# Final node projection batched by group of five nodes, with its transposed features kept in the retired edge-feature buffers, and a new order of two PE steps in the stage-1 loop

A Trainium2 kernel in raw Bass, reviewed for correctness before it was run.

## The reference

~~~python
import numpy as np
import jax
import jax.numpy as jnp
def _softmax(x, axis=-1):
    return jax.nn.softmax(x, axis=axis)
def _gelu(x):
    return jax.nn.gelu(x, approximate=True)
def _silu(x):
    return jax.nn.silu(x)
def _sigmoid(x):
    return jax.nn.sigmoid(x)
def _layernorm(x, axis=-1, eps=1e-05):
    m = jnp.mean(x, axis=axis, keepdims=True)
    v = jnp.var(x, axis=axis, keepdims=True)
    return (x - m) / jnp.sqrt(v + eps)
def _scatter_add(tgt, idx, src, axis=0):
    return tgt.at[idx].add(src)
def _segment_sum(src, seg, n):
    return jax.ops.segment_sum(src, seg, n)
kernel_name = 'mk_gnn_resnorm_d2_gnn_r32_dec835'
def setup_inputs(seed: int=0):
    np.random.seed(seed)
    _w = jnp.asarray
    def _rec_inputs():
        import jax
        import jax.numpy as jnp
        _gk = jax.random.key(seed)
        x = -0.000202 + 1 * jax.random.normal(jax.random.fold_in(_gk, 1), (3125, 64), jnp.float32)
        src = jax.random.randint(jax.random.fold_in(_gk, 2), (100000,), 0, 3125, jnp.int32)
        dst = jax.random.randint(jax.random.fold_in(_gk, 3), (100000,), 0, 3125, jnp.int32)
        _o = jnp.argsort(dst, stable=True)
        src = src[_o]
        dst = dst[_o]
        edge_attr_16 = -0.00010739 + 0.99994 * jax.random.normal(jax.random.fold_in(_gk, 12), (100000, 16), jnp.float32)
        edge_attr_32 = -8.62073e-06 + 0.999901 * jax.random.normal(jax.random.fold_in(_gk, 13), (100000, 32), jnp.float32)
        edge_type_3 = jax.random.randint(jax.random.fold_in(_gk, 14), (100000,), 0, 3, jnp.int32)
        node_type_2 = jax.random.randint(jax.random.fold_in(_gk, 15), (3125,), 0, 2, jnp.int32)
        return (x, src, dst, edge_attr_16, edge_attr_32, edge_type_3, node_type_2)
    x, src, dst, edge_attr_16, edge_attr_32, edge_type_3, node_type_2 = _rec_inputs()
    def _L0_gnn_setup():
        import jax, jax.numpy as jnp
        import numpy as np
        N, M = (3125, 25000)
        F_IN, F_E, H = (64, 16, 64)
        T_NODE, T_EDGE = (2, 3)
        HEAD_DIM = 16.0
        def _node_proj(x, W, b, node_type):
            p = jnp.einsum('nf,tfh->tnh', x, W) + b[:, None, :]
            return jnp.take_along_axis(p, node_type[None, :, None], axis=0)[0]
        key = jax.random.key(seed)
        ks = jax.random.split(key, 16)
        inp = {'x': jax.random.normal(ks[0], (N, F_IN), jnp.float32), 'edge_feat': jax.random.normal(ks[1], (M, F_E), jnp.float32), 'node_type': jax.random.randint(ks[2], (N,), 0, T_NODE, jnp.int32), 'edge_src': jax.random.randint(ks[3], (M,), 0, N, jnp.int32), 'edge_dst': jax.random.randint(ks[4], (M,), 0, N, jnp.int32), 'edge_type': jax.random.randint(ks[5], (M,), 0, T_EDGE, jnp.int32)}
        s_n = 1.0 / np.sqrt(F_IN)
        s_e = 1.0 / np.sqrt(F_E)
        for i, name in enumerate(['W1', 'W2', 'W3', 'W4']):
            inp[name] = jax.random.normal(ks[6 + i], (T_NODE, F_IN, H), jnp.float32) * s_n
            inp['b' + name[1]] = jax.random.normal(ks[10 + i], (T_NODE, H), jnp.float32) * 0.01
        inp['W5'] = jax.random.normal(ks[14], (T_EDGE, F_E, H), jnp.float32) * s_e
        inp['b5'] = jax.random.normal(ks[15], (T_EDGE, H), jnp.float32) * 0.01
        return inp
    _L0_gnn_all = _L0_gnn_setup()
    _L0_gnn_in = {k: v for k, v in _L0_gnn_all.items() if k in ('W1', 'b1', 'W2', 'b2', 'W3', 'b3', 'W4', 'b4', 'W5', 'b5')}
    del _L0_gnn_all
    def _L1_gnn_setup():
        import jax, jax.numpy as jnp
        import numpy as np
        N_NODES = 3125
        N_EDGES = 31250
        D_NODE = 64
        D_EDGE = 32
        D_OUT = 64
        EPS = 1e-07
        BETA = 1.0
        key = jax.random.key(seed)
        ks = jax.random.split(key, 6)
        node_feats = jax.random.normal(ks[0], (N_NODES, D_NODE), dtype=jnp.float32)
        edge_feats = jax.random.normal(ks[1], (N_EDGES, D_EDGE), dtype=jnp.float32)
        src = jax.random.randint(ks[2], (N_EDGES,), 0, N_NODES, dtype=jnp.int32)
        dst = jax.random.randint(ks[3], (N_EDGES,), 0, N_NODES, dtype=jnp.int32)
        We = jax.random.normal(ks[4], (D_EDGE, D_OUT), dtype=jnp.float32) / np.sqrt(D_EDGE)
        be = jnp.zeros((D_OUT,), dtype=jnp.float32)
        Wm = jax.random.normal(ks[5], (D_NODE, D_OUT), dtype=jnp.float32) / np.sqrt(D_NODE)
        bm = jnp.zeros((D_OUT,), dtype=jnp.float32)
        return {'node_feats': node_feats, 'edge_feats': edge_feats, 'src': src, 'dst': dst, 'We': We, 'be': be, 'Wm': Wm, 'bm': bm}
    _L1_gnn_all = _L1_gnn_setup()
    _L1_gnn_in = {k: v for k, v in _L1_gnn_all.items() if k in ('We', 'be', 'Wm', 'bm')}
    del _L1_gnn_all
    return {'x': x, 'src': src, 'dst': dst, 'edge_attr_16': edge_attr_16, 'edge_attr_32': edge_attr_32, 'edge_type_3': edge_type_3, 'node_type_2': node_type_2, 'L0_gnn_W1': _L0_gnn_in['W1'], 'L0_gnn_b1': _L0_gnn_in['b1'], 'L0_gnn_W2': _L0_gnn_in['W2'], 'L0_gnn_b2': _L0_gnn_in['b2'], 'L0_gnn_W3': _L0_gnn_in['W3'], 'L0_gnn_b3': _L0_gnn_in['b3'], 'L0_gnn_W4': _L0_gnn_in['W4'], 'L0_gnn_b4': _L0_gnn_in['b4'], 'L0_gnn_W5': _L0_gnn_in['W5'], 'L0_gnn_b5': _L0_gnn_in['b5'], 'L1_gnn_We': _L1_gnn_in['We'], 'L1_gnn_be': _L1_gnn_in['be'], 'L1_gnn_Wm': _L1_gnn_in['Wm'], 'L1_gnn_bm': _L1_gnn_in['bm']}
def reference(x, src, dst, edge_attr_16, edge_attr_32, edge_type_3, node_type_2, L0_gnn_W1, L0_gnn_b1, L0_gnn_W2, L0_gnn_b2, L0_gnn_W3, L0_gnn_b3, L0_gnn_W4, L0_gnn_b4, L0_gnn_W5, L0_gnn_b5, L1_gnn_We, L1_gnn_be, L1_gnn_Wm, L1_gnn_bm):
    import jax
    import jax.numpy as jnp
    def _L0_gnn_ref(x, edge_feat, W1, b1, W2, b2, W3, b3, W4, b4, W5, b5, node_type, edge_src, edge_dst, edge_type):
        import jax, jax.numpy as jnp
        import numpy as np
        N, M = (3125, 25000)
        F_IN, F_E, H = (64, 16, 64)
        T_NODE, T_EDGE = (2, 3)
        HEAD_DIM = 16.0
        def _node_proj(x, W, b, node_type):
            p = jnp.einsum('nf,tfh->tnh', x, W) + b[:, None, :]
            return jnp.take_along_axis(p, node_type[None, :, None], axis=0)[0]
        n = x.shape[0]
        h1 = _node_proj(x, W1, b1, node_type)
        h2 = _node_proj(x, W2, b2, node_type)
        h3 = _node_proj(x, W3, b3, node_type)
        h4 = _node_proj(x, W4, b4, node_type)
        w5e = jnp.einsum('mf,mfh->mh', edge_feat, W5[edge_type]) + b5[edge_type]
        num = jnp.sum(h3[edge_dst] * (h4[edge_src] + w5e), axis=-1)
        score = jax.nn.softmax((num / jnp.sqrt(HEAD_DIM))[:, None], axis=-1)[:, 0]
        msg = score[:, None] * (h2[edge_src] + w5e)
        out = h1 + jax.ops.segment_sum(msg, edge_dst, num_segments=n)
        return out
    def _L1_gnn_ref(node_feats, edge_feats, src, dst, We, be, Wm, bm):
        import jax, jax.numpy as jnp
        import numpy as np
        N_NODES = 3125
        N_EDGES = 31250
        D_NODE = 64
        D_EDGE = 32
        D_OUT = 64
        EPS = 1e-07
        BETA = 1.0
        n = node_feats.shape[0]
        m = node_feats[src] + (edge_feats @ We + be)
        m = jax.nn.relu(m) + EPS
        z = m * BETA
        zmax = jax.ops.segment_max(z, dst, num_segments=n)
        ez = jnp.exp(z - zmax[dst])
        denom = jax.ops.segment_sum(ez, dst, num_segments=n)
        a = ez / denom[dst]
        agg = jax.ops.segment_sum(m * a, dst, num_segments=n)
        feats = node_feats + agg
        return feats @ Wm + bm
    x = _layernorm(x + _L0_gnn_ref(x, edge_attr_16, L0_gnn_W1, L0_gnn_b1, L0_gnn_W2, L0_gnn_b2, L0_gnn_W3, L0_gnn_b3, L0_gnn_W4, L0_gnn_b4, L0_gnn_W5, L0_gnn_b5, node_type_2, src, dst, edge_type_3), axis=-1)
    x = _layernorm(x + _L1_gnn_ref(x, edge_attr_32, src, dst, L1_gnn_We, L1_gnn_be, L1_gnn_Wm, L1_gnn_bm), axis=-1)
    return x
_drawn_inputs = setup_inputs
def setup_inputs(seed=0):
    import zlib
    import numpy as np
    out = dict(_drawn_inputs(seed))
    spreads = {'L1_gnn_be': (0.0, 0.1), 'L1_gnn_bm': (0.0, 0.1)}
    factors = {'L0_gnn_b1': 53.308}
    for name, (base, spread) in spreads.items():
        noise = np.random.default_rng([zlib.crc32(name.encode()), seed]).standard_normal(out[name].shape)
        drawn = base * np.exp(spread * noise) if base else spread * noise
        out[name] = jnp.asarray(drawn.astype(out[name].dtype))
    for name, factor in factors.items():
        out[name] = (out[name] * factor).astype(out[name].dtype)
    return out
~~~

## The kernel before

This version passed the check below.

Parts that the change does not touch are left out, as marked.

~~~python
import concourse.bass as bass
from concourse import mybir
from contextlib import ExitStack
N_NODES = 3125
N_EDGES = 100000
C = 64
F0, F1 = 16, 32
T_EDGE = 3
P = 128
NP = 125
NT = N_NODES // NP
CH = 512
TILES = CH // P
CHUNKS = 2 * -(-N_EDGES // (4 * CH))
HALF = CHUNKS * CH
EP = 2 * HALF
ROW = 256
ROWS = EP // ROW
PER_P = EP // P
CUT_ROW = 2 * (HALF - 1)
DUMP = EP
EPS = 1e-7
LN_EPS = 1e-5
GROUPS = 5
GT = NT // GROUPS
NT_DVE = 8
RING = 8
AHEAD = 5
ZEROS = 28
ZEROS_EARLY = 10
WHOLE = NP // 16 * 16
BIG = 1e30
EACH = CHUNKS // 2
PAIRS = EACH
SPLIT = 2
KT = (NT + SPLIT - 1) // SPLIT
KHALF = (KT + 1) // 2
PE_J = TILES - 1
PE_EDGES = 2 * P
PAIR_EDGES = 2 * PE_EDGES
RING1 = 4
SLOTS = 4
FEATS1 = 4
ROUND = float(2 ** 23)
def gnn_program(nc, t, out):
    f32, bf16, f16, i32 = mybir.dt.float32, mybir.dt.bfloat16, mybir.dt.float16, mybir.dt.int32
    ALU, ACT, AX = mybir.AluOpType, mybir.ActivationFunctionType, mybir.AxisListType
    ctx = ExitStack()
    with ctx:
        def sb(name, shape, dt=f32):
            return ctx.enter_context(nc.sbuf_tensor(name, shape, dt))
        def pb(name, cols):
            return ctx.enter_context(nc.psum_tensor(name, [P, cols], f32))
        def sem(name):
            return ctx.enter_context(nc.semaphore(name))
        def sems(name):
            return [sem(f"{name}_{s}") for s in range(2)]
        def scratch(name, shape, dt=f32):
            return nc.dram_tensor(name, shape, dt).ap()
# ... lines 60 to 92 left out
        H = H_all[0:NP, :, :]
# ... lines 94 to 139 left out
        feat = [sb(f"feat{s}", [P, CH]) for s in range(2)]
        featm = [sb(f"featm{s}", [P, CH]) for s in range(2)]
        keep = [sb(f"keep{s}", [P, CH], bf16) for s in range(2)]
        inj = [sb(f"inj{s}", [P, TILES, 2 * C]) for s in range(2)]
# ... lines 144 to 165 left out
        slot_rows = msg[0][:, :].bitcast(f16)[0:CHUNKS, 0:2 * PE_EDGES]
        slots, parts = ([zeros[:, :].bitcast(f16)[:, b * PAIR_EDGES:(b + 1) * PAIR_EDGES] for b in at]
                        for at in (range(SLOTS), range(SLOTS, SLOTS + 2)))
        hot = [b[0:NP, :].bitcast(bf16).rearrange("p (k e) -> p k e", k=KT) for b in (late_all, edge_lists)]
        table = [ntype_all[:, :].bitcast(bf16)[:, q * 2 * KT * C:(q + 1) * 2 * KT * C].rearrange("p (i c) -> p i c", c=C)
                 for q in range(3)]
        feat1 = feat + featm
        relu = relu + [prod[0][:, :]]
        own = [b[:, :, :].rearrange("p j c -> p (j c)") for b in inj]
        acc, x1 = (typed[0][0:NP, a, :, :] for a in range(2))
        got0_all = typed[1][:, 0, :, :]
        got0, across = got0_all[0:NP, :, :], typed[1][0:NP, 1, :, :]
        far_part = typed[1][0:NP, :, :, :].rearrange("p a i c -> p (a i c)").rearrange("p (i q c) -> p i q c", q=2, c=C)
        sq, centred = H[:, :, 2 * C:3 * C], H[:, :, 3 * C:4 * C]
        cut0 = sb("cut0", [NP, C])
        mean = sb("mean", [NP, NT])
        var = sb("var", [NP, NT])
        std = sb("std", [NP, NT])
        rstd = sb("rstd", [NP, NT])
        got1 = H[:, :, 0:2 * C].rearrange("p i (q c) -> p i q c", q=2)
        cut1 = sb("cut1", [NP, 2, C])
        mx = sb("mx", [NP, 2, C])
        mm = sb("mm", [NP, C])
        dmx = sb("dmx", [NP, 2, C])
        wgt = sb("wgt", [NP, 2, C])
        featsT = [sb(f"featsT{s}", [C + 1, NP]) for s in range(2)]
        wide = [pb(f"wide{s}", 2 * CH) for s in range(2)]
        bank = [pb(f"bank{b}", CH) for b in range(4)]
        q2 = [w[:, 0:CH] for w in wide]
        q4 = [w[:, CH:2 * CH] for w in wide]
        p_inj, p_num, p_prob, p_out0 = bank
        p_m, p_decay, p_out1 = bank[0:3], bank[3], wide[0]
        p_hot = [wide[1][:, s * CH:(s + 1) * CH] for s in range(2)]
        s_const, s_nodes, s_edges = sem("s_const"), sem("s_nodes"), sem("s_edges")
        s_wzero, s_weights, s_ones = sem("s_wzero"), sem("s_weights"), sem("s_ones")
        s_keys, s_iota, s_zeros = sem("s_keys"), sem("s_iota"), sem("s_zeros")
        s_half, s_signs = sem("s_half"), sem("s_signs")
        s_typed, s_proj, s_sel = sem("s_typed"), sem("s_proj"), sem("s_sel")
        s_h24, s_h3, s_rowlists, s_lists = sem("s_h24"), sem("s_h3"), sem("s_rowlists"), sem("s_lists")
        s_row_i, s_end, s_shift = sem("s_row_i"), sem("s_end"), sem("s_shift")
        s_first_i, s_last_i, s_injzero, s_inj = sem("s_first_i"), sem("s_last_i"), sem("s_injzero"), sem("s_inj")
# ... lines 207 to 218 left out
        s_cut, s_square, s_squared, s_var, s_sqrt, s_x1, s_x1_out = (sem("s_cut"), sem("s_square"), sem("s_squared"),
                                                                      sem("s_var"), sem("s_sqrt"), sem("s_x1"), sem("s_x1_out"))
        s_got = [sem(f"s_got_{g}") for g in range(GROUPS)]
        z_ready, relu_ready = sems("z_ready"), sems("relu_ready")
        first_ready, before_ready, y_ready, own_relu = sems("first_ready"), sems("before_ready"), sems("y_ready"), sems("own_relu")
# ... lines 224 to 232 left out
        s_mb, s_maxwide, s_maxps, s_dmx, s_wgt = (sem("s_mb"), sem("s_maxwide"),
                                                                  sem("s_maxps"), sem("s_dmx"), sem("s_wgt"))
        s_feats, s_fT, s_fTsb, s_y = sem("s_feats"), sem("s_fT"), sem("s_fTsb"), sem("s_y")
        block = ctx.enter_context(nc.Block())
        def chunk_of(c):
            return (c % 2, c // 2, c) if 0 <= c < CHUNKS else None
        def steps(step, before, after):
# ... lines 240 to 247 left out
        def _(sp):
# ... lines 249 to 255 left out
            sp.dma_start(idx[:, 0:RING, :], all_idx[:, 0:RING, :]).then_inc(s_idx[0], 16)
            sp.dma_start(ident[:, :], t["ident"]).then_inc(s_const, 16)
            sp.dma_start(half_sum[:, :], t["half_sum"]).then_inc(s_const, 16)
            sp.dma_start(type_of_row[:, :], t["type_of_row"]).then_inc(s_const, 16)
            sp.dma_start(x_sb[:, :, :], t["x"].rearrange("(p i) c -> p i c", i=NT)).then_inc(s_const, 16)
            sp.wait_ge(s_wzero, 2)
            for h in range(2):
# ... lines 263 to 266 left out
                sp.dma_start(we[b + F1:b + F1 + 1, b:b + C], t["be"]).then_inc(s_weights, 16)
            sp.dma_start(wm[0:C, :], t["Wm"]).then_inc(s_weights, 16)
            sp.dma_start(wm[C:C + 1, :], t["bm"]).then_inc(s_weights, 16)
            flat = d_inj[0:EP, :].rearrange("(z p r) c -> z p (r c)", z=ZEROS, p=P)
            sp.wait_ge(s_zeros, 1)
# ... lines 272 to 281 left out
            def load_features0(s, r, of_edge):
                wait(sp, masked[s], r)
                for h in range(2):
                    sp.dma_start(types[s][h * C:(h + 1) * C, :],
                                 d_type[:, bass.ds(of_edge[h], CH)].to_broadcast([C, CH])).then_inc(feat_in[s], 16)
                    sp.dma_start(feat[s][h * C:h * C + T_EDGE * F0, :],
                                 t["ea16x3T"][:, bass.ds(of_edge[h], CH)]).then_inc(feat_in[s], 16)
            def load_keep(s, r, of_edge):
                wait(sp, keep_copied[s], r)
                wait(sp, h3_ready[s], r)
                for h in range(2):
                    sp.dma_start(keep[s][h * C:(h + 1) * C, :],
                                 d_keep[:, bass.ds(of_edge[h], CH)].to_broadcast([C, CH])).then_inc(keep_in[s], 16)
            def load_inj(s, r, of_inj):
                wait(sp, injT[s], r)
                sp.dma_start(inj[s][:, :, :], d_inj[bass.ds(of_inj, 2 * CH), :]
                             .rearrange("(p j h) c -> p j (h c)", j=TILES, h=2)).then_inc(inj_in[s], 16)
            def halves(c):
                return [c * CH, c * CH + HALF]
            sp.wait_ge(s_lists, 48)
            sp.wait_ge(s_ones, 5)
            for c in range(2):
                load_features0(c, 0, halves(c))
                load_keep(c, 0, halves(c))
            sp.wait_ge(s_h24, 32)
            for z in range(ZEROS_EARLY, ZEROS):
                sp.dma_start(flat[z], zeros[:, :]).then_inc(s_injzero, 16)
            sp.wait_ge(s_fix, 16)
            sp.wait_ge(s_inj, 16 * NT)
            sp.dma_start(d_inj[1:2, :], fix[0:1, :]).then_inc(s_fixed, 16)
            sp.wait_ge(s_fixed, 16)
            for c in range(2):
                load_inj(c, 0, c * (2 * CH))
            for c in range(2, CHUNKS):
                s, r = c % 2, c // 2
                load_features0(s, r, halves(c))
# ... lines 318 to 352 left out
            for c in range(2):
                load_pen(c, 0, halves(c))
            for g in range(GROUPS):
                sp.wait_ge(s_x1, g + 1)
                sp.dma_start(d_x1.rearrange("(p i) c -> p i c", i=NT)[:, g * GT:(g + 1) * GT, :],
                             x1[:, g * GT:(g + 1) * GT, :]).then_inc(s_x1_out, 16)
            for c in range(CHUNKS):
                if c % 2 == 0 and c // 2 + SLOTS < PAIRS:
# ... lines 361 to 368 left out
                sp.wait_ge(stored[s], 16 * 2 * EACH)
            sp.dma_start(cut1[:, :, :], d_run1[CUT_ROW:CUT_ROW + 1, :].rearrange("a (q c) -> a q c", q=2).to_broadcast([NP, 2, C])).then_inc(s_cut, 16)
            for g in range(GROUPS):
                sp.wait_ge(s_x1, GROUPS + g + 1)
                sp.dma_start(out.rearrange("(p i) c -> p i c", i=NT)[:, g * GT:(g + 1) * GT, :],
                             x1[:, g * GT:(g + 1) * GT, :]).then_inc(s_x1_out, 16)
            sp.wait_ge(s_x1_out, 2 * 16 * GROUPS)
        @block.gpsimd
        def _(pool):
            pool.iota(node_i[:, :], pattern=[[1, NT]], base=0, channel_multiplier=NT).then_inc(s_iota, 1)
            pool.iota(lane_i[:, :], pattern=[[0, 1]], base=0, channel_multiplier=HALF).then_inc(s_iota, 1)
            pool.iota(slot_i[:, :], pattern=[[1, KT]], base=0, channel_multiplier=KT).then_inc(s_iota, 1)
            pool.memset(w5[:, :], 0.0).then_inc(s_wzero, 1)
            pool.memset(we[:, :], 0.0).then_inc(s_wzero, 1)
            for s in range(2):
                pool.memset(featsT[s][:, :], 1.0).then_inc(s_ones, 1)
                pool.memset(feat[s][:, :], 1.0).then_inc(s_ones, 1)
            pool.memset(ones[:, :], 1.0).then_inc(s_ones, 1)
            pool.wait_ge(s_row_i, 1)
            for i in range(NT):
                pool.indirect_dma_start(out=found_all[:, i, :], out_offset=None, in_=t["dst"],
                                        in_offset=bass.IndirectOffsetOnAxis(ap=row_i[:, i:i + 1], axis=0)).then_inc(s_got[i // GT], 16)
            def gather0(c):
                if c in (0, RING):
                    pool.wait_ge(s_idx[c // RING], 16)
                if c == 2:
                    pool.wait_ge(s_end, 1)
                if c >= RING:
                    pool.wait_ge(q2_ready[c % 2], (c - RING) // 2 + 1)
                for j in range(2 * TILES):
                    pool.indirect_dma_start(out=ring[c % RING][:, j % TILES, j // TILES, :], out_offset=None, in_=d_h24,
                                            in_offset=bass.IndirectOffsetOnAxis(ap=idx[:, c, j:j + 1], axis=0)).then_inc(got_rows[c % RING], 16)
            def gather1(c):
                if c >= RING1:
                    pool.wait_ge(z_ready[c % 2], (c - RING1) // 2 + 1)
                for h in range(2):
                    for j in range(PE_J):
                        at = h * TILES + j
                        pool.indirect_dma_start(out=rows1[c % RING1][:, j, h, :], out_offset=None, in_=d_x1,
                                                in_offset=bass.IndirectOffsetOnAxis(ap=idx[:, c, at:at + 1], axis=0)).then_inc(got_rows[c % RING1], 16)
            pool.wait_ge(s_h24, 32)
            for c in range(AHEAD):
# ... lines 411 to 424 left out
            for i in range(NT):
                pool.indirect_dma_start(out=got0_all[:, i, :], out_offset=None, in_=d_run0,
                                        in_offset=bass.IndirectOffsetOnAxis(ap=last_i[:, i:i + 1], axis=0)).then_inc(s_got[i // GT], 16)
            pool.wait_ge(s_x1_out, 16 * GROUPS)
            for c in range(CHUNKS):
                gather1(c)
# ... lines 431 to 438 left out
            for i in range(NT):
                pool.indirect_dma_start(out=H_all[:, i, 0:2 * C], out_offset=None, in_=d_run1,
                                        in_offset=bass.IndirectOffsetOnAxis(ap=last_i[:, i:i + 1], axis=0)).then_inc(s_got[i // GT], 16)
        @block.scalar
        def _(act):
# ... lines 444 to 455 left out
            for i in range(NT):
                act.wait_ge(s_proj, i + 1)
                act.activation(H[:, i, :], bank[i % 4][0:NP, 0:4 * C], ACT.Copy).then_inc(s_sel, 1)
            act.wait_ge(s_sel, NT)
            act.dma_start(d_h3.rearrange("(p i) c -> p i c", i=NT), H[:, :, 3 * C:4 * C]).then_inc(s_h3, 16)
            act.wait_ge(s_columnsT, 1)
            act.activation(slot_rows, bank[3][0:CHUNKS, 0:2 * PE_EDGES], ACT.Copy).then_inc(s_slot_rows, 1)
            act.wait_ge(s_slot_rows, 1)
            for q, rows in enumerate((d_slot, d_part)):
# ... lines 465 to 470 left out
            def widen(s, r, c):
                act.wait_ge(prob_ready[s], r + 1)
                wait(act, probT[s], r)
                act.activation(prob_wide[s][:, :, :, :], prob[s][:, :, :, :].to_broadcast([P, TILES, 2, C]),
                               ACT.Copy).then_inc(wide_ready[s], 1)
            def copies(s, r, c):
                act.wait_ge(keep_in[s], 32 * (r + 1))
                wait(act, run_ready[s], r)
                act.activation(keep_late[s][:, :], keep[s][:, :], ACT.Copy).then_inc(keep_copied[s], 1)
                act.wait_ge(q2_ready[s], r + 1)
                wait(act, msg_ready[s], r)
                act.activation(q2_sb[s][:, :], q2[s], ACT.Copy).then_inc(q2_copied[s], 1)
            def store0(s, r, c):
                act.wait_ge(runT[s], r + 1)
                wait(act, stored[s], 16 * r)
                act.activation(stage0[s][:, :, :].rearrange("p j c -> p (j c)"), p_out0[:, :], ACT.Copy).then_inc(staged[s], 1)
                act.wait_ge(staged[s], r + 1)
                act.dma_start(d_run0[bass.ds(2 * CH * c, 2 * CH), :].rearrange("(p j h) c -> p j (h c)", j=TILES, h=2),
# ... lines 489 to 494 left out
            def square_and_root(g, first):
                act.wait_ge(s_square, first + g + 1)
                act.activation(sq[:, g * GT:(g + 1) * GT, :], centred[:, g * GT:(g + 1) * GT, :], ACT.Square).then_inc(s_squared, 1)
                act.wait_ge(s_var, first + g + 1)
                act.activation(std[:, g * GT:(g + 1) * GT], var[:, g * GT:(g + 1) * GT], ACT.Sqrt).then_inc(s_sqrt, 1)
            for g in range(GROUPS):
                square_and_root(g, 0)
            act.wait_ge(s_x1, GROUPS)
            act.activation(table[0][:, 0:NT, :], x1, ACT.Copy).then_inc(s_rounded, 1)
            act.wait_ge(s_left, 1)
            act.activation(table[1][:, 0:NT, :], across, ACT.Copy).then_inc(s_rounded, 1)
            def messages(s, r, c):
                act.wait_ge(z_ready[s], r + 1)
# ... lines 508 to 528 left out
            def store1(s, r, c):
                act.wait_ge(stored[s], 16 * (EACH + r))
                for q in range(2):
                    act.wait_ge(runT[s], EACH + 2 * r + q + 1)
                    act.activation(stage1[s][:, :, :, q, :], p_out1[:, q * CH:(q + 1) * CH].rearrange("p (j h c) -> p j h c", j=TILES, h=2),
                                   ACT.Copy).then_inc(staged[s], 1)
                act.wait_ge(staged[s], EACH + 2 * r + 2)
                act.dma_start(d_run1[bass.ds(2 * CH * c, 2 * CH), :].rearrange("(p j h) c -> p (j h c)", j=TILES, h=2),
                              stage1[s][:, :, :, :, :].rearrange("p j h q c -> p (j h q c)")).then_inc(stored[s], 16)
            for c in range(-2, CHUNKS + 1):
                if 0 <= c < CHUNKS:
                    for work in (decays, store_max, decay):
                        work(*chunk_of(c))
                if c >= 1:
                    store1(*chunk_of(c - 1))
                if c + 2 < CHUNKS:
                    messages(*chunk_of(c + 2))
            act.wait_ge(s_dmx, 1)
            act.activation(wgt[:, :, :], dmx[:, :, :], ACT.Exp).then_inc(s_wgt, 1)
            for g in range(GROUPS):
                for i in range(g * GT, (g + 1) * GT):
                    act.wait_ge(s_fT, i + 1)
                    if i >= 2:
                        act.wait_ge(s_y, i - 1)
                    act.activation(featsT[i % 2][0:C, :], bank[i % 2][0:C, 0:NP], ACT.Copy).then_inc(s_fTsb, 1)
                square_and_root(g, GROUPS)
        @block.tensor
        def _(pe):
            pe.wait_ge(s_nodes, 16 * 8)
            pe.wait_ge(s_typed, 2)
            for i in range(NT):
                if i >= 4:
                    pe.wait_ge(s_sel, i - 3)
                for k in range(2):
                    ins = pe.matmul(bank[i % 4][0:NP, 0:4 * C], x_typed[k][:, i:N_NODES:NT], w_nodes[:, k, :],
                                    start=(k == 0), stop=(k == 1))
                ins.then_inc(s_proj, 1)
            pe.wait_ge(s_sel, NT)
            pe.wait_ge(s_ones, 5)
            pe.wait_ge(s_mbcol, 1)
            pe.wait_ge(s_const, 16 * 4)
            pe.wait_ge(s_columns, 1)
            for q in range(4):
                ins = pe.matmul(bank[3][0:CHUNKS, q * P:(q + 1) * P], columns[:, q // 2, q % 2, :], ident[:, :], is_transpose=True,
                                start=True, stop=True)
            ins.then_inc(s_columnsT, 1)
            pe.matmul(bank[2][0:C, 0:1], ones[:, :], mb_col[:, :], start=True, stop=True).then_inc(s_mbps, 1)
            pe.wait_ge(s_weights, 16 * 10)
            pe.wait_ge(s_mb_i, 1)
            def project0(s, r, c):
                pe.wait_ge(masked[s], r + 1)
                wait(pe, prod_ready[s], r)
                pe.matmul(q4[s], w5[:, :], featm[s][:, :], start=True, stop=True)
                pe.wait_ge(got_rows[c % RING], 16 * 2 * TILES * (c // RING + 1))
                rows = [ring[c % RING][:, j, :, :].rearrange("p h c -> p (h c)") for j in range(TILES)]
                for j in range(TILES):
                    ins = pe.matmul(q4[s][:, j:CH:TILES], rows[j][:, 1:4 * C:2], ident[:, :], is_transpose=True,
                                    start=False, stop=True, skip_group_check=True)
                ins.then_inc(q4_ready[s], 1)
                wait(pe, q2_copied[s], r)
                pe.matmul(q2[s], w5[:, :], featm[s][:, :], start=True, stop=True)
                for j in range(TILES):
                    ins = pe.matmul(q2[s][:, j:CH:TILES], rows[j][:, 0:4 * C:2], ident[:, :], is_transpose=True,
                                    start=False, stop=True, skip_group_check=True)
                ins.then_inc(q2_ready[s], 1)
                pe.wait_ge(inj_in[s], 16 * (r + 1))
                if c > 0:
                    pe.wait_ge(h3_ready[1 - s], r + s)
                for j in range(TILES):
                    ins = pe.matmul(p_inj[:, j:CH:TILES], inj[s][:, j, :], ident[:, :], is_transpose=True,
                                    start=True, stop=True)
                ins.then_inc(injT[s], 1)
            def numerator(s, r, c):
# ... lines 602 to 604 left out
                for j in range(TILES):
                    ins = pe.matmul(p_num[:, 2 * j:2 * j + 2], prod[s][:, j:CH:TILES], half_sum[:, :], start=True, stop=True)
                ins.then_inc(num_ready[s], 1)
            def turn_prob(s, r, c):
# ... lines 609 to 611 left out
                for j in range(TILES):
                    ins = pe.matmul(p_prob[:, j:CH:TILES], prob_wide[s][:, j, :, :].rearrange("p h c -> p (h c)"), ident[:, :],
                                    is_transpose=True, start=True, stop=True)
                ins.then_inc(probT[s], 1)
            def turn_run(s, r, c):
# ... lines 617 to 621 left out
                for j in range(TILES):
                    ins = pe.matmul(p_out0[:, j * P:(j + 1) * P], run[s][:, j:CH:TILES], ident[:, :], is_transpose=True,
                                    start=True, stop=True)
                ins.then_inc(runT[s], 1)
            def step0(chunk):
# ... lines 627 to 629 left out
            steps(step0, 1, 2)
            def project1(s, r, c):
                pe.wait_ge(feat1_in[c % FEATS1], feat1_base[c % FEATS1] + 32 * (c // FEATS1 + 1))
                if c >= 3:
                    pe.wait_ge(mexp_ready[1 - s], (c - 3) // 2 + 1)
                pe.matmul(p_m[c % 3][:, :], we[:, :], feat1[c % FEATS1][:, :], start=True, stop=True)
                pe.wait_ge(got_rows[c % RING1], rows_of_stage0(c % RING1) + 16 * 2 * PE_J * (c // RING1 + 1))
                for j in range(PE_J):
                    pe.matmul(p_m[c % 3][:, j:CH:TILES], rows1[c % RING1][:, j, :, :].rearrange("p h c -> p (h c)"), ident[:, :],
                              is_transpose=True, start=False, stop=True, skip_group_check=True)
                u = c // 2
                pe.wait_ge(own_ready[u % 2], u // 2 + 1)
                for h in range(2):
                    at = s * PE_EDGES + h * P
                    ins = pe.matmul(p_m[c % 3][:, PE_J:CH:TILES], merge[:, h, :], own[u % 2][:, at:at + P],
                                    start=False, stop=True, skip_group_check=True)
                ins.then_inc(z_ready[s], 1)
            def pick(u, half):
# ... lines 648 to 651 left out
                for k in range(half * KHALF, KT if half else KHALF):
                    for q in range(3):
                        ins = pe.matmul(p_hot[s], table[q][:, SPLIT * k:SPLIT * (k + 1), :].rearrange("p b c -> p (b c)"), hot[s][:, k, :],
                                        start=(k == 0 and q == 0), stop=(k == KT - 1 and q == 2), skip_group_check=True)
                if half:
                    ins.then_inc(picked[s], 1)
            def turn1(s, r, c):
                for q, (src, ready) in enumerate(((run_s[s], s_run[s]), (run_n[s], n_run[s]))):
                    pe.wait_ge(ready, r + 1)
                    if c > 0:
                        pe.wait_ge(staged[1 - s], EACH + 2 * (r + s) - 1 + q)
                    for j in range(TILES):
                        ins = pe.matmul(p_out1[:, q * CH + j * P:q * CH + (j + 1) * P], src[:, j:CH:TILES], ident[:, :],
                                        is_transpose=True, start=True, stop=True)
                    ins.then_inc(runT[s], 1)
            pe.wait_ge(s_left, 2)
            for half in range(2):
                pick(0, half)
            for c in range(-2, CHUNKS + 1):
                if c + 2 < CHUNKS:
                    project1(*chunk_of(c + 2))
                u, half = (c + 4) // 2, c % 2
                if u < PAIRS:
                    pick(u, half)
                if c >= 1:
                    turn1(*chunk_of(c - 1))
            pe.wait_ge(s_maxwide, 1)
            for b in range(2):
                ins = pe.matmul(bank[2][0:NP, b * C:(b + 1) * C], max_ab_wide[:, b, :], ident[0:C, 0:C],
                                start=True, stop=True)
            ins.then_inc(s_maxps, 1)
            for i in range(NT):
                g = i // GT
                pe.wait_ge(s_feats, g + 1)
                if i >= 2:
                    pe.wait_ge(s_fTsb, i - 1)
                pe.matmul(bank[i % 2][0:C, 0:NP], acc[:, i, :], ident[0:NP, 0:NP], is_transpose=True,
                          start=True, stop=True).then_inc(s_fT, 1)
                if g >= 2:
                    pe.wait_ge(s_square, GROUPS + g - 1)
                at = slice(i % GT * C, (i % GT + 1) * C)
                pe.matmul(wide[g % 2][0:NP, at], ident[0:NP, 0:NP], x1[:, i, :], start=True, stop=True)
                pe.wait_ge(s_fTsb, i + 1)
                pe.matmul(wide[g % 2][0:NP, at], featsT[i % 2][:, :], wm[:, :], start=False, stop=True,
                          skip_group_check=True).then_inc(s_y, 1)
        @block.vector
        def _(dve):
            linked = [0]
            def then(ins):
                linked[0] += 1
                ins.then_inc(s_vec, 1)
                dve.wait_ge(s_vec, linked[0])
            def nodes_of(ap):
                return ap.unsqueeze(2).to_broadcast([NP, ap.shape[1], C])
            def channels_of(ap, tiles=NT):
                return ap.unsqueeze(1).to_broadcast([NP, tiles, C])
            def edge_row(edge):
                then(dve.tensor_scalar(in_row[:, :], edge[:, :], float(HALF), float(1 - 2 * HALF), ALU.is_ge, ALU.mult))
                then(dve.scalar_tensor_tensor(tmp_n[:, :], edge[:, :], 2.0, in_row[:, :], ALU.mult, ALU.add))
            dve.memset(zeros[:, :], 0.0).then_inc(s_zeros, 1)
# ... lines 712 to 757 left out
            for i in range(NT):
                dve.wait_ge(s_got[i // GT], 16 * GT)
                ins = dve.tensor_scalar(le[i % 4][:, 0:ROW], found[:, i, :], node[:, i:i + 1], 0.0, ALU.is_le, ALU.add,
                                        accum_out=in_row[:, i:i + 1])
# ... lines 762 to 781 left out
            dve.wait_ge(s_mbps, 1)
            dve.tensor_tensor(mb_i[:, :], bank[2][0:C, 0:1], lane[:, :], ALU.add).then_inc(s_mb_i, 1)
            for s in range(2):
                dve.memset(h3d[s][:, :], 0.0)
# ... lines 786 to 841 left out
            def layer_norm(src, g, first):
                at = slice(g * GT, (g + 1) * GT)
                then(dve.tensor_reduce(mean[:, at], src, AX.X, ALU.add))
                then(dve.tensor_scalar(mean[:, at], mean[:, at], 1.0 / C, None, ALU.mult))
                dve.tensor_tensor(centred[:, at, :], src, nodes_of(mean[:, at]), ALU.subtract).then_inc(s_square, 1)
                dve.wait_ge(s_squared, first + g + 1)
                then(dve.tensor_reduce(var[:, at], sq[:, at, :], AX.X, ALU.add))
                dve.tensor_scalar(var[:, at], var[:, at], 1.0 / C, LN_EPS, ALU.mult, ALU.add).then_inc(s_var, 1)
                dve.wait_ge(s_sqrt, first + g + 1)
                then(dve.reciprocal(rstd[:, at], std[:, at]))
# ... lines 852 to 880 left out
            then(dve.tensor_tensor(across, channels_of(cut0[:, :]), nodes_of(cross[:, :]), ALU.mult))
            dve.tensor_tensor(acc[:, :, :], acc[:, :, :], across, ALU.add).then_inc(s_ones1, 1)
            dve.wait_ge(s_ones1, 1)
            for g in range(GROUPS):
                at = slice(g * GT, (g + 1) * GT)
                dve.wait_ge(s_got[g], 2 * 16 * GT)
                then(dve.tensor_tensor(got0[:, at, :], got0[:, at, :], nodes_of(has_edges[:, at]), ALU.mult))
                then(dve.tensor_tensor(acc[:, at, :], acc[:, at, :], got0[:, at, :], ALU.add))
                layer_norm(acc[:, at, :], g, 0).then_inc(s_x1, 1)
            dve.wait_ge(s_x1, GROUPS)
            dve.wait_ge(s_rounded, 1)
            dve.tensor_tensor(across, x1, table[0][:, 0:NT, :], ALU.subtract).then_inc(s_left, 1)
            dve.wait_ge(s_rounded, 2)
            dve.tensor_tensor(table[2][:, 0:NT, :], across, table[1][:, 0:NT, :], ALU.subtract).then_inc(s_left, 1)
# ... lines 895 to 925 left out
                    dve.wait_ge(n_run[1 - s], r + s)
                dve.tensor_tensor_scan(run_n[s][:, :], p_decay[:, :], mexp[s][:, :], run_n[1 - s][:, CH - 1:CH],
                                       ALU.mult, ALU.add).then_inc(n_run[s], 1)
            for c in range(-2, CHUNKS + 1):
                if c % 2 == 0 and (c + 2) // 2 < PAIRS:
                    of_part((c + 2) // 2)
                if 0 <= c < CHUNKS:
                    maxima(*chunk_of(c))
                if c >= 1:
                    summands(*chunk_of(c - 1))
                u, half = (c + 6) // 2, c % 2
                if u < PAIRS:
                    one_hot(u, half)
                if c >= 1:
                    sums(*chunk_of(c - 1))
            dve.wait_ge(s_mb, 32)
            then(dve.tensor_tensor(max_ab[:, 0:1], before[1][0:C, CH - 1:CH], p_m[(CHUNKS - 1) % 3][0:C, CH - 1:CH], ALU.max))
            then(dve.tensor_tensor(max_ab[:, 1:2], max_ab[:, 1:2], max_ab[:, 2:3], ALU.max))
            dve.tensor_copy(max_ab_wide[:, :, :], max_ab[:, 0:2].unsqueeze(2).to_broadcast([C, 2, NP])).then_inc(s_maxwide, 1)
            dve.wait_ge(s_maxps, 1)
            then(dve.tensor_copy(mx[:, :, :], bank[2][0:NP, 0:2 * C].rearrange("p (q c) -> p q c", q=2)))
            then(dve.tensor_tensor(mm[:, :], mx[:, 0, :], mx[:, 1, :], ALU.max))
            dve.tensor_tensor(dmx[:, :, :], mx[:, :, :], mm[:, :].unsqueeze(1).to_broadcast([NP, 2, C]), ALU.subtract).then_inc(s_dmx, 1)
            dve.wait_ge(s_wgt, 1)
            dve.wait_ge(s_cut, 32)
            then(dve.tensor_tensor(late[:, :, 0, :], channels_of(wgt[:, 1, :]), nodes_of(cross[:, :]), ALU.mult))
            then(dve.tensor_tensor(late[:, :, 0, :], late[:, :, 0, :], nodes_of(not_cross[:, :]), ALU.add))
            then(dve.tensor_tensor(late[:, :, 1, :], late[:, :, 0, :], nodes_of(has_edges[:, :]), ALU.mult))
            then(dve.tensor_tensor(cut1[:, :, :], cut1[:, :, :], wgt[:, 0:1, :].to_broadcast([NP, 2, C]), ALU.mult))
            for q in range(2):
                then(dve.tensor_tensor(far_part[:, :, q, :], channels_of(cut1[:, q, :]), nodes_of(cross[:, :]), ALU.mult))
            def features_of(g):
                at = slice(g * GT, (g + 1) * GT)
                dve.wait_ge(s_got[g], 3 * 16 * GT)
                then(dve.tensor_tensor(got1[:, at, :, :], got1[:, at, :, :], late[:, at, :, :], ALU.mult))
                then(dve.tensor_tensor(got1[:, at, :, :], got1[:, at, :, :], far_part[:, at, :, :], ALU.add))
                then(dve.reciprocal(acc[:, at, :], got1[:, at, 0, :]))
                then(dve.tensor_tensor(acc[:, at, :], got1[:, at, 1, :], acc[:, at, :], ALU.mult))
                dve.tensor_tensor(acc[:, at, :], x1[:, at, :], acc[:, at, :], ALU.add).then_inc(s_feats, 1)
            def normalised(g):
                dve.wait_ge(s_y, (g + 1) * GT)
                ins = layer_norm(wide[g % 2][0:NP, 0:GT * C].rearrange("p (i c) -> p i c", c=C), g, GROUPS)
                ins.then_inc(s_x1, 1)
            for g in range(GROUPS):
                features_of(g)
                if g >= 1:
                    normalised(g - 1)
            normalised(GROUPS - 1)
def kernel(x, src, dst, edge_attr_16, edge_attr_32, edge_type_3, node_type_2,
           L0_gnn_W1, L0_gnn_b1, L0_gnn_W2, L0_gnn_b2, L0_gnn_W3, L0_gnn_b3, L0_gnn_W4, L0_gnn_b4,
           L0_gnn_W5, L0_gnn_b5, L1_gnn_We, L1_gnn_be, L1_gnn_Wm, L1_gnn_bm):
    import numpy as np
    import concourse.bacc as bacc
    from concourse.bass_utils import run_bass_kernel_spmd as run
    def padded(a, value):
        return np.concatenate([np.asarray(a), np.full(EP - N_EDGES, value, np.int32)])
# ... lines 982 to 988 left out
    arrays = {
# ... lines 990 to 1003 left out
        "Wm": L1_gnn_Wm, "bm": np.asarray(L1_gnn_bm).reshape(1, C),
        "ident": np.eye(P, dtype=np.float32),
        "half_sum": np.kron(np.eye(2), np.ones((C, 1))).astype(np.float32),
        "type_of_row": type_of_row.astype(np.float32).reshape(P, 1),
    }
    nc = bacc.Bacc("TRN2", target_bir_lowering=False, num_devices=1)
    feed, aps = {}, {}
    for name, a in arrays.items():
        a = np.ascontiguousarray(a)
        feed[f"in_{name}"] = a
        aps[name] = nc.dram_tensor(f"in_{name}", a.shape, mybir.dt.from_np(a.dtype), kind="ExternalInput").ap()
    out = nc.dram_tensor("out", (N_NODES, C), mybir.dt.float32, kind="ExternalOutput").ap()
# ... lines 1016 to 1018 left out
~~~

## The change

The tail of the second layer handles a whole group of five nodes per handshake between PE and ACT, instead of one node at a time. Four transposes share `bank[0]` and the fifth uses `bank[1]`. ACT evacuates each bank with one copy, and `s_y` counts groups. The transposed features and their row of ones live in `feat` and `featm`, which are idle by then, so the separate `featsT` tensors and their memsets go away. In the chunk loop `pick` is issued before `project1`, so that PE has work while it waits for `own_ready`.

~~~diff
--- before.py
+++ after.py
@@ -187,9 +187,9 @@
         mx = sb("mx", [NP, 2, C])
         mm = sb("mm", [NP, C])
         dmx = sb("dmx", [NP, 2, C])
         wgt = sb("wgt", [NP, 2, C])
-        featsT = [sb(f"featsT{s}", [C + 1, NP]) for s in range(2)]
+        featsT = [[b[0:C + 1, 0:(GT - 1) * NP] for b in feat], [b[0:C + 1, 0:(GT - 1) * NP] for b in featm]]
         wide = [pb(f"wide{s}", 2 * CH) for s in range(2)]
         bank = [pb(f"bank{b}", CH) for b in range(4)]
         q2 = [w[:, 0:CH] for w in wide]
         q4 = [w[:, CH:2 * CH] for w in wide]
@@ -298,9 +298,9 @@
                              .rearrange("(p j h) c -> p j (h c)", j=TILES, h=2)).then_inc(inj_in[s], 16)
             def halves(c):
                 return [c * CH, c * CH + HALF]
             sp.wait_ge(s_lists, 48)
-            sp.wait_ge(s_ones, 5)
+            sp.wait_ge(s_ones, 3)
             for c in range(2):
                 load_features0(c, 0, halves(c))
                 load_keep(c, 0, halves(c))
             sp.wait_ge(s_h24, 32)
@@ -380,9 +380,8 @@
             pool.iota(slot_i[:, :], pattern=[[1, KT]], base=0, channel_multiplier=KT).then_inc(s_iota, 1)
             pool.memset(w5[:, :], 0.0).then_inc(s_wzero, 1)
             pool.memset(we[:, :], 0.0).then_inc(s_wzero, 1)
             for s in range(2):
-                pool.memset(featsT[s][:, :], 1.0).then_inc(s_ones, 1)
                 pool.memset(feat[s][:, :], 1.0).then_inc(s_ones, 1)
             pool.memset(ones[:, :], 1.0).then_inc(s_ones, 1)
             pool.wait_ge(s_row_i, 1)
             for i in range(NT):
@@ -545,13 +544,13 @@
                     messages(*chunk_of(c + 2))
             act.wait_ge(s_dmx, 1)
             act.activation(wgt[:, :, :], dmx[:, :, :], ACT.Exp).then_inc(s_wgt, 1)
             for g in range(GROUPS):
-                for i in range(g * GT, (g + 1) * GT):
-                    act.wait_ge(s_fT, i + 1)
-                    if i >= 2:
-                        act.wait_ge(s_y, i - 1)
-                    act.activation(featsT[i % 2][0:C, :], bank[i % 2][0:C, 0:NP], ACT.Copy).then_inc(s_fTsb, 1)
+                if g >= 2:
+                    act.wait_ge(s_y, g - 1)
+                for n, (a, b) in enumerate(((0, GT - 1), (GT - 1, GT))):
+                    act.wait_ge(s_fT, 2 * g + n + 1)
+                    act.activation(featsT[g % 2][n][0:C, 0:(b - a) * NP], bank[n][0:C, 0:(b - a) * NP], ACT.Copy).then_inc(s_fTsb, 1)
                 square_and_root(g, GROUPS)
         @block.tensor
         def _(pe):
             pe.wait_ge(s_nodes, 16 * 8)
@@ -563,9 +562,9 @@
                     ins = pe.matmul(bank[i % 4][0:NP, 0:4 * C], x_typed[k][:, i:N_NODES:NT], w_nodes[:, k, :],
                                     start=(k == 0), stop=(k == 1))
                 ins.then_inc(s_proj, 1)
             pe.wait_ge(s_sel, NT)
-            pe.wait_ge(s_ones, 5)
+            pe.wait_ge(s_ones, 3)
             pe.wait_ge(s_mbcol, 1)
             pe.wait_ge(s_const, 16 * 4)
             pe.wait_ge(s_columns, 1)
             for q in range(4):
@@ -667,34 +666,39 @@
             pe.wait_ge(s_left, 2)
             for half in range(2):
                 pick(0, half)
             for c in range(-2, CHUNKS + 1):
-                if c + 2 < CHUNKS:
-                    project1(*chunk_of(c + 2))
                 u, half = (c + 4) // 2, c % 2
                 if u < PAIRS:
                     pick(u, half)
+                if c + 2 < CHUNKS:
+                    project1(*chunk_of(c + 2))
                 if c >= 1:
                     turn1(*chunk_of(c - 1))
             pe.wait_ge(s_maxwide, 1)
             for b in range(2):
                 ins = pe.matmul(bank[2][0:NP, b * C:(b + 1) * C], max_ab_wide[:, b, :], ident[0:C, 0:C],
                                 start=True, stop=True)
             ins.then_inc(s_maxps, 1)
-            for i in range(NT):
-                g = i // GT
+            for g in range(GROUPS):
                 pe.wait_ge(s_feats, g + 1)
-                if i >= 2:
-                    pe.wait_ge(s_fTsb, i - 1)
-                pe.matmul(bank[i % 2][0:C, 0:NP], acc[:, i, :], ident[0:NP, 0:NP], is_transpose=True,
-                          start=True, stop=True).then_inc(s_fT, 1)
+                for n, (a, b) in enumerate(((0, GT - 1), (GT - 1, GT))):
+                    if g >= 1:
+                        pe.wait_ge(s_fTsb, 2 * g - 1 + n)
+                    for k in range(a, b):
+                        ins = pe.matmul(bank[n][0:C, (k - a) * NP:(k - a + 1) * NP], acc[:, g * GT + k, :], ident[0:NP, 0:NP], is_transpose=True,
+                                        start=True, stop=True)
+                    ins.then_inc(s_fT, 1)
                 if g >= 2:
                     pe.wait_ge(s_square, GROUPS + g - 1)
-                at = slice(i % GT * C, (i % GT + 1) * C)
-                pe.matmul(wide[g % 2][0:NP, at], ident[0:NP, 0:NP], x1[:, i, :], start=True, stop=True)
-                pe.wait_ge(s_fTsb, i + 1)
-                pe.matmul(wide[g % 2][0:NP, at], featsT[i % 2][:, :], wm[:, :], start=False, stop=True,
-                          skip_group_check=True).then_inc(s_y, 1)
+                for k in range(GT):
+                    pe.matmul(wide[g % 2][0:NP, k * C:(k + 1) * C], ident[0:NP, 0:NP], x1[:, g * GT + k, :], start=True, stop=True)
+                for n, (a, b) in enumerate(((0, GT - 1), (GT - 1, GT))):
+                    pe.wait_ge(s_fTsb, 2 * g + n + 1)
+                    for k in range(a, b):
+                        ins = pe.matmul(wide[g % 2][0:NP, k * C:(k + 1) * C], featsT[g % 2][n][:, (k - a) * NP:(k - a + 1) * NP], wm[:, :],
+                                        start=False, stop=True, skip_group_check=True)
+                ins.then_inc(s_y, 1)
         @block.vector
         def _(dve):
             linked = [0]
             def then(ins):
@@ -937,8 +941,11 @@
                 if u < PAIRS:
                     one_hot(u, half)
                 if c >= 1:
                     sums(*chunk_of(c - 1))
+            for n in range(2):
+                dve.memset(feat[n][C:C + 1, :], 1.0)
+                then(dve.memset(featm[n][C:C + 1, :], 1.0))
             dve.wait_ge(s_mb, 32)
             then(dve.tensor_tensor(max_ab[:, 0:1], before[1][0:C, CH - 1:CH], p_m[(CHUNKS - 1) % 3][0:C, CH - 1:CH], ALU.max))
             then(dve.tensor_tensor(max_ab[:, 1:2], max_ab[:, 1:2], max_ab[:, 2:3], ALU.max))
             dve.tensor_copy(max_ab_wide[:, :, :], max_ab[:, 0:2].unsqueeze(2).to_broadcast([C, 2, NP])).then_inc(s_maxwide, 1)
@@ -962,9 +969,9 @@
                 then(dve.reciprocal(acc[:, at, :], got1[:, at, 0, :]))
                 then(dve.tensor_tensor(acc[:, at, :], got1[:, at, 1, :], acc[:, at, :], ALU.mult))
                 dve.tensor_tensor(acc[:, at, :], x1[:, at, :], acc[:, at, :], ALU.add).then_inc(s_feats, 1)
             def normalised(g):
-                dve.wait_ge(s_y, (g + 1) * GT)
+                dve.wait_ge(s_y, g + 1)
                 ins = layer_norm(wide[g % 2][0:NP, 0:GT * C].rearrange("p (i c) -> p i c", c=C), g, GROUPS)
                 ins.then_inc(s_x1, 1)
             for g in range(GROUPS):
                 features_of(g)
~~~

## The check

The check is the build for the chip, then a run in the instruction-level simulator with its race detector on. The run must end, and the outputs must be finite and agree with the reference within bounds. The ways it can end:

A. it passes
B. a data race: two accesses to the same memory (SBUF, PSUM or DRAM) that nothing orders, a PSUM bank conflict among them
C. a semaphore race: a wait that different increments can meet, or an increment or clear that is not ordered with a wait and can change what the wait sees
D. deadlock or hang: instructions wait on each other for ever, whether the build finds the cycle, the simulator stops, or the run times out
E. NaN or inf turns up in an output or on the way
F. wrong values: finite, but they differ from the reference by more than the check allows
G. a read of memory that was never written or still holds another tile's data, or an access out of bounds
H. the build refuses the kernel: no space, an operand or instruction that the hardware rules do not allow, or a check of the builder such as low-precision accumulation
I. the chip stops the program with an error

## The review, before the run

**Least trusted place: accumulation in `wide[g % 2]`.** The old loop ran, per node, the identity matmul of `x1` with `start=True` and then at once the `featsT` matmul with `start=False` on the same 64 columns. The new code first runs five matmuls `pe.matmul(wide[g % 2][0:NP, k * C:(k + 1) * C], ident[0:NP, 0:NP], x1[...], start=True, stop=True)`. Only then come the five with `start=False`.

All five outputs lie in columns 0 to 319, which is one 2 KiB bank, and 125 partitions touch all four quadrants. The Trainium skill's page "PSUM — Partial Sum Buffer" says that a starting matmul clears the written-bits of the whole bank in the quadrants it touches and leaves the data. A later non-starting matmul overwrites wherever the bit is clear.

Tracing one group:
- k=0 sets the bits of columns 0–63. k=1 clears the bank and sets 64–127. This repeats through k=4.
- After k=4 only columns 256–319 have their bits set.
- The `start=False` matmuls for k=0..3 find clear bits and replace `x1` with `feats @ Wm + bm`. Only k=4 adds.

So 20 of every 25 nodes per partition, 2500 of 3125 rows, are normalised without the residual `x1`. `x1` comes out of a layer norm and has unit scale, so the loss is far beyond any tolerance. The result stays finite. `skip_group_check=True` silences the group check, and `stop=True` on the starts leaves no open group to complain about.

Other places with `start=False` (`q4`, `q2`, `p_m`, `p_hot`) have one full-width start per bank, and in the node projection each start is followed at once by its own accumulation on the same columns, so they do not suffer. Several starts in `p_out0`, and the new transposes in `bank[0]`, are harmless because nothing accumulates there.

**Semaphores, checked.**
- `s_ones`: two `feat` memsets and `ones` give 3, and both visible waits ask for 3.
- `s_fT`: two increments per group; ACT waits for `2 * g + n + 1`.
- `s_fTsb`: two per group. Reuse of `bank[n]` waits for `2 * g - 1 + n`, which is ACT's copy of group g-1. The readers wait for `2 * g + n + 1`.
- `s_y`: one per group. ACT's wait for `g - 1` covers PE's last read of `featsT[g % 2]` in group g-2. DVE waits for `g + 1`.
- `wide` reuse: `s_square` at `GROUPS + g - 1` is DVE's last read for group g-2.

**Deadlock in the tail.** DVE runs features 0, features 1, normalised 0, and so on. PE group 0 needs only `s_feats` 1 and ACT's two copies. ACT's `square_and_root(0)` needs `s_y` 1. Each later group depends on earlier ones only.

**Swapped `pick` and `project1`.** At even c, `pick((c+4)//2, 0)` needs the one-hot that DVE builds in trip c-2, and the accumulator that `of_part` freed in trip c-2. `project1(c + 2)` needs `own_ready` from DVE trip c, whose pick finished in PE trip c-1. Neither waits on the `project1` now behind it. The first picks rely on one-hots built before the loop, since the loop's own start at pair 2.

**Borrowed buffers.** DVE sets row 64 of `feat` and `featm` after the last `sums`. By then it is ordered behind the last `z_ready`, hence behind every feature load and every `project1` read. PE sees the ones through `s_feats`, a later increment on the in-order DVE queue. ACT writes rows 0–63 only after `s_fT`. No read is uninitialised: row 64 is filled over all 512 columns and 500 are used.

**Shapes.** The four transposes take 500 columns, within the bank's 512. K is 65 on both operands, and partition 64 is a legal start. In the tail, ACT and PE work on different banks or are ordered by `s_fT` and `s_fTsb`.

Chances: A 3%, B 2%, C 1%, D 2%, E 1%, F 89%, G 1%, H 1%, I 0%.

Forecast: F

## The result

The version gave wrong values.

~~~text
output 0 (3125, 64): relative error 4.055e-01 (under 2e-2 is asked for); farthest at (1778, 13): 0.9429971575737 for -1.1044248342514038
~~~

## Why

**The fault.** The tail of PE splits what used to be one pair of matmuls per node into two loops per group. The first loop is:

`for k in range(GT):`
`pe.matmul(wide[g % 2][0:NP, k * C:(k + 1) * C], ident[0:NP, 0:NP], x1[:, g * GT + k, :], start=True, stop=True)`

The second loop adds `featsT[g % 2][n]` times `wm` into the same columns with `start=False`.

All five outputs lie in columns 0 to 319 of `wide[g % 2]`, so in one bank of 512 fp32. A starting matmul clears the written-bits of the whole bank in the quadrants it touches, and 125 partitions touch all four. It leaves the data.

After k=0 the bits of columns 0–63 are set. The start of k=1 clears them and sets 64–127, and so on. After k=4 only columns 256–319 are marked.

The non-starting matmuls for k=0 to 3 meet clear bits and overwrite `x1`. Only k=4 adds. Four nodes in five, 2500 of the 3125 rows, reach `layer_norm` as `feats @ Wm + bm` without the residual.

The old loop had just as many starts in that bank. There, each identity matmul was followed by its own accumulation before the next node's start. A later start cleared bits of columns already finished, which did no harm.

**The message.** `out` is laid out as `(p i) c` with 25 nodes per partition. Row 1778 is 71·25 + 3, so i=3, which is group 0 and k=3: one of the nodes that lose `x1`.

The size also fits, as a rough estimate that takes the figure for a norm ratio. Spread over 80% of the rows, 0.4055 is about 0.45 per row. That is what dropping a unit-variance term from a sum does when the remaining term has a variance near 4. The output stays finite because the lost term only changes what is normalised.

**Why nothing objected earlier.** The order of the matmuls is fixed on one engine, so there is no race. Each starting matmul also says `stop=True`, and the accumulating ones carry `skip_group_check=True`.

**Repair.** No repair is shown. The smallest that the evidence supports is to move the identity matmul into the second loop, directly before the accumulating matmul of the same k (not run). That restores the order that passed before, and keeps the batched transposes, copies and semaphores.

Two others rest on the written-bit rule alone (not run). One is `start=(k == 0)` on the identity matmuls, with `skip_group_check=True`: later ones find clear bits, overwrite and set them. The other is a single starting matmul over all 320 columns. By that rule each of these would remove the cause.

The smaller `s_ones` counts, the memsets of row 64 and the swap of `pick` with `project1` have no part in this arithmetic.

**Not settled.** Only one element is printed. The rows with k=4 are not shown, so the run does not prove that they are right. A second, smaller fault hidden under this one is not excluded.

## On a chip

Yes: it would give the same finite wrong rows on a chip, with no error raised. The Trainium skill's page "PSUM — Partial Sum Buffer" reports from trn2 silicon that a starting matmul clears the bits of its whole bank and that a later non-starting matmul then overwrites the partial sum. This kernel itself was not run on a chip.

## The review in hindsight

The review forecast F and named the cause. The deciding step was to follow the written-bits through all five starts: "After k=4 only columns 256–319 have their bits set." It set this against the old loop, where each start was followed at once by its own accumulation on the same columns.

It also separated this place from the other banks with several starts, by asking whether anything accumulates there afterwards. Its count of 2500 lost rows fits the reported element, whose row falls at k=3. The run shows no flaw in its other findings, though it does not confirm each of them either.

## What to carry to other kernels

When matmuls that share a PSUM bank are regrouped, list every start and every accumulation in that bank in issue order, and track which columns are still marked as written. A start clears the marks of the whole bank in its quadrants, so disjoint columns do not protect an unfinished sum. Where every piece has its own start and all share the bank and quadrants, starting all of them first and accumulating afterwards adds only onto the last one started; the earlier ones are overwritten. Where `skip_group_check=True` stands, do not count on the group check to catch it.
